# A change to a kernel

A Trainium2 kernel in raw Bass. Each change is traced through the code before it is run; then its result is given, and at the end why.

## The inputs

From the reference program:

~~~python
kernel_name = 'mk_vit_tower_postln_d1_tok_img768_r4_71e3e2'
~~~

The reference program's inputs, by name, type and shape:

~~~text
x: float32 [16, 3, 96, 96]
L0_tok_Wp: float32 [192, 768]
L0_tok_bp: float32 [192]
L0_attn_w_qkv: float32 [192, 2304]
L0_attn_w_out: float32 [768, 192]
L0_attn_b_out: float32 [192]
L0_ffn_Wqk: float32 [192, 384]
L0_ffn_bqk: float32 [384]
L0_ffn_Wv: float32 [3, 192, 64]
L0_ffn_bv: float32 [3, 64]
L0_ffn_conv_w: float32 [64, 1, 3]
L0_ffn_conv_b: float32 [64]
L0_ffn_glob: float32 [4, 64]
L0_ffn_pos_bias: float32 [64, 64]
L0_ffn_Wg1: float32 [192, 32]
L0_ffn_bg1: float32 [32]
L0_ffn_Wg2: float32 [32, 3]
L0_ffn_bg2: float32 [3]
L0_ffn_Wp: float32 [192, 192]
L0_ffn_bp: float32 [192]
~~~

## The kernel

This version passes the check below. Parts that the changes do not touch are left out, as marked.

~~~python
from contextlib import ExitStack
import concourse.bass as bass
from concourse import mybir
F32 = mybir.dt.float32
F32R = mybir.dt.float32r
BF16 = mybir.dt.bfloat16
ALU = mybir.AluOpType
ACT = mybir.ActivationFunctionType
AX = mybir.AxisListType
IMAGES, TOK, SLOT = 16, 36, 64
GROUPS, GI = 2, 8
GT = GI * TOK
DIM, NCH = 192, 2
DUP = 256
PATCH, PK = 768, 6
PAIRS, HD = 6, 64
SCALE = 0.125
WINDOW_SIDE = 32
NEG = -1.0e30
C_IDENT, C_CAUSAL, C_OUTSIDE, C_EPS, C_MEAN = 0, 128, 164, 165, 166
C_END = C_MEAN + 128
B_TOK, B_OUT, B_FFN, B_QK, B_CONVW, B_CONVB, B_G1 = 0, 2, 4, 6, 10, 13, 14
B_END = 15
F_GATE = 512
F_VAL = F_GATE + 128
F_PROJ = F_VAL + DIM
F_END = F_PROJ + DUP
X_PIECES = [slice(0, 1), slice(1, 2), slice(2, 4), slice(4, 6)]
X_LATER = [slice(0, 3), slice(3, 6)]
QK_PIECES = [slice(0, 1), slice(1, 2), slice(2, 4), slice(4, 6)]
WARM_UP = 20
TILE_IMAGES = [(0, 3), (3, 6), (6, 8)]
TILES = len(TILE_IMAGES)
ROWS = 3 * TOK
FV_TILES = [(0, 1), (2,)]
KEYS = TOK + 1
QK_RING = 3
ENTRIES = ([("attn", g, p) for g in range(GROUPS) for p in range(PAIRS)]
           + [("ffn", g, p) for g in range(GROUPS) for p in range(2)])
ENTRY_OF = {e: n for n, e in enumerate(ENTRIES)}
PE_ORDER = """
em 0, em 1, em 2, em 3, em 4, em 5, em 6, qk 0, em 7, em 8, em 9, qk 1, s 0, v 0 0, s 1, em 10, em 11
v 0 1, t 0, qk 2, v 0 2, s 2, t 1, qk 3, rows 0, s 3, pv 0, qk 4, v 1 0, t 2, qk 5, pv 1, s 4, v 1 1, pv 2
s 5, v 1 2, t 3, qk 6, pv 3, t 4, qk 7, s 6, t 5, pv 4, s 7, qk 8, pv 5, outa 0 0, outb 0 0, t 6, s 8
outa 0 1, outb 0 1, outa 0 2, outb 0 2, pv 6, qk 9, t 7, tr 0, s 9, qk 10, t 8, pv 7, s 10, gate 0, t 9
qk 11, fv 0 0, s 11, t 10, pv 8, pv 9, fv 0 1, lg 0, pv 10, t 11, outa 1 0, pv 11, outa 1 1, outb 1 0
outb 1 1, outa 1 2, outb 1 2, qk 12, tr 1, s 12, qk 13, gate 1, s 13, t 12, qk 14, lg 1, pv 12, t 13
fv 1 0, qk 15, pv 13, s 14, s 15, fv 1 1, res2 0 0, one2 0 0, out2 0 0, res2 0 1, one2 0 1, out2 0 1, t 14
res2 0 2, one2 0 2, out2 0 2, pv 14, t 15, tr2 0, res2 1 0, pv 15, res2 1 1, one2 1 0, one2 1 1, out2 1 0
out2 1 1, res2 1 2, one2 1 2, out2 1 2, tr2 1
"""
ACT_ORDER = """
xs 0, xs 1, xs 2, xs 3, xs 4, xs 5, wq 0, xs 6, xs 7, xs 8, hh 0, wq 1, xs 9, xs 10, cq 0, wv 0, cq 1
xs 11, wq 2, ex 0, ex 1, cv 0 0, wq 3, wq 4, cv 0 1, cq 2, sp 0, cv 0 2, hh 1, wq 5, sp 1, cq 3, ex 2
br 0, cq 4, oh 0, cv 1 0, wo 0, ex 3, oh 1, cq 5, sp 2, oh 2, ex 4, cv 1 1, cv 1 2, sp 3, cq 6, ex 5, sp 4
oh 3, cq 7, ex 6, oh 4, sp 5, cq 8, ex 7, oh 5, sp 6, rs 0 0, rs 0 1, wf 0, rs 0 2, ex 8, cq 9, oh 6, h1 0
sp 7, cq 10, ex 9, sp 8, cg 0, sp 9, ex 10, oh 7, cq 11, oh 8, ex 11, sp 10, oh 9, oh 10, sp 11, ge 0
oh 11, rs 1 0, rs 1 1, rs 1 2, cq 12, h1 1, ex 12, cq 13, cg 1, ex 13, sp 12, cq 14, ge 1, sp 13, oh 12
oh 13, cq 15, ex 14, ex 15, rs2 0 0, sp 14, rs2 0 1, rs2 0 2, sp 15, fin 0, oh 14, oh 15, rs2 1 0, rs2 1 1
rs2 1 2, fin 1
"""
DVE_ORDER = """
xs 0, xs 1, xs 2, xs 3, xs 4, xs 5, xs 6, hl 0, xs 7, xs 8, xs 9, wv 0, im 0, xs 10, sh 0, xs 11, sh 1
nm 0, nm 1, hl 1, sh 2, br 0, pm 0, nm 2, sh 3, ol 0, nm 3, ol 1, sh 4, sh 5, ol 2, nm 4, nm 5, sh 6, ol 3
nm 6, ol 4, sh 7, ol 5, st 0 0, nm 7, ap 0 0, st 0 1, sh 8, ap 0 1, st 0 2, ap 0 2, nm 8, h1 0, ol 6, sh 9
nm 9, sh 10, nm 10, ol 7, cf 0 0, sh 11, ol 8, nm 11, cf 0 1, ol 9, ol 10, gd 0, ol 11, st 1 0, st 1 1
ap 1 0, ap 1 1, st 1 2, ap 1 2, cn 12, h1 1, sh 12, nm 12, sh 13, nm 13, gd 1, cn 14, ol 12, ol 13, sh 14
cf 1 0, nm 14, sh 15, st2 0 0, cf 1 1, st2 0 1, nm 15, st2 0 2, ap2 0 0, ap2 0 1, ap2 0 2, ol 14, fin 0
ol 15, st2 1 0, st2 1 1, st2 1 2, ap2 1 0, ap2 1 1, ap2 1 2, fin 1
"""
def steps_of(order):
    return [(w[0], *map(int, w[1:])) for w in (t.split() for t in order.replace("\n", ",").split(",")) if w]
PE_STEPS, ACT_STEPS, DVE_STEPS = steps_of(PE_ORDER), steps_of(ACT_ORDER), steps_of(DVE_ORDER)
def vit_tower(nc, x_t, tok_w, w_qk, w_v, w_out, f_w, f_g2, f_bv, pos_bias, biases, consts, bf_consts, out_t):
    with ExitStack() as ctx:
        def sb(name, shape, dt=F32):
            return ctx.enter_context(nc.sbuf_tensor(name, shape, dt))
        def sem(name):
            return ctx.enter_context(nc.semaphore(name))
# ... lines 80 to 85 left out
        wqk_f = sb("wqk_f", [128, PAIRS, NCH, 256])
# ... lines 87 to 95 left out
        ffn_hi = sb("ffn_hi", [128, NCH, F_END], F32R)
# ... lines 97 to 116 left out
        qc_t = sb("qc_t", [HD, GI, TOK])
        v_t = [sb("v_t", [128, TILES, PATCH])[:],
               x_f[:].rearrange("p g k t -> p (g k t)")[:, 0:TILES * PATCH].rearrange("p (j d) -> p j d", d=PATCH)]
        fv_t = wv_f[:].rearrange("p c (j d) -> p (c j) d", d=DIM)
        d_t = sb("d_t", [128, 2, GI, KEYS])
        p_t = sb("p_t", [128, 2, GT])
        pt_t = sb("pt_t", [ROWS, 2, TILES, 2, 3, TOK])
        image_t = sb("image_t", [ROWS, 3])
        mx_t = sb("mx_t", [128, n_seq, GI])
        sm_t = sb("sm_t", [128, n_seq, 3, GI])
        o_hi = x_hi
        o_lo = x_lo
        y_hi, y_lo = (t[:].rearrange("p k d -> p (k d)")[:, 0:GROUPS * 2 * GT].rearrange(
            "p (g c t) -> p g c t", g=GROUPS, c=2) for t in (tw_hi, tw_lo))
        ones_f = sb("ones_f", [128, 128])
        ones_r = sb("ones_r", [128, ROWS], F32R)
        ident_r = sb("ident_r", [128, 128], F32R)
        diag = sb("diag", [128, 2, DIM])
        rows_r = sb("rows_r", [128, 2, DIM], F32R)
        ln_st = sb("ln_st", [ROWS, TILES, 6])
        ln_mv = sb("ln_mv", [ROWS, TILES, 2])
        ln_ln = sb("ln_ln", [ROWS, TILES, 1])
        ln_rs = sb("ln_rs", [ROWS, TILES, 1])
        g1_t = sb("g1_t", [33, GI, SLOT])
        conv_b = sb("conv_b", [HD, 1])
        spare = wqk_f[:].rearrange("p a c d -> p (a c d)")
        n_gm, n_gs = GROUPS * 5 * GI * 3, GROUPS * 6 * GI
        gm = spare[:, 0:n_gm].rearrange("p (g z i e) -> p g z i e", g=GROUPS, z=5, e=3)
        gs = spare[:, n_gm:n_gm + n_gs].rearrange("p (g z i) -> p g z i", g=GROUPS, z=6)
        tok_t = spare[0:ROWS, 1024:1024 + 256 * TILES].rearrange("p (t d) -> p t d", d=256)
        wgt = sb("wgt", [128, GROUPS, 2, GI])
        out_s = tw_f[:].rearrange("p k d -> p (k d)")[:, 0:GROUPS * NCH * GT].rearrange(
            "p (g c t) -> p g c t", g=GROUPS, c=NCH)
        proj = [ctx.enter_context(nc.psum_tensor(f"proj{i}", [128, 512], F32)) for i in range(3)]
        score = [ctx.enter_context(nc.psum_tensor(f"score{i}", [128, 512], F32)) for i in range(2)]
        trans = ctx.enter_context(nc.psum_tensor("trans", [128, TILES, 2, SLOT], F32))
        outp = [ctx.enter_context(nc.psum_tensor(f"outp{i}", [128, 512], F32)) for i in range(2)]
        embed_bank = [score, outp]
        ld_const, ld_wv, ld_wo, ld_ffn, ld_small = (sem(s) for s in ("ld_const", "ld_wv", "ld_wo", "ld_ffn", "ld_small"))
        ld_x = [[sem(f"ld_x{g}{n}") for n in range(len(pieces))] for g, pieces in enumerate((X_PIECES, X_LATER))]
        ld_tok = [sem(f"ld_tok{n}") for n in range(len(X_PIECES))]
        ld_qk = [sem(f"ld_qk{n}") for n in range(len(QK_PIECES))]
        ld_bias = sem("ld_bias")
        st_out, zeros_s = sem("st_out"), sem("zeros_s")
        zeroed, band_s = sem("zeroed"), sem("band_s")
        tok_hi, tok_lo, x_hi_s, x_lo_s = (sem(s) for s in ("tok_hi", "tok_lo", "x_hi_s", "x_lo_s"))
        qk_hi, qk_lo, wv_hi_s, wv_lo_s, wo_hi_s, wo_lo_s = (
            sem(s) for s in ("qk_hi", "qk_lo", "wv_hi_s", "wv_lo_s", "wo_hi_s", "wo_lo_s"))
        posmask_s, image_s, conv_b_s = sem("posmask_s"), sem("image_s"), sem("conv_b_s")
        ffn_hi_s, ffn_lo_s, h1_hi_s, h1_lo_s = (sem(s) for s in ("ffn_hi_s", "ffn_lo_s", "h1_hi_s", "h1_lo_s"))
        embedded = sem("embedded")
        h_hi_s, h_lo_s = sem("h_hi_s"), sem("h_lo_s")
        diag_s, ident_s, rows_hi_s, rows_s = (sem(s) for s in ("diag_s", "ident_s", "rows_hi_s", "rows_s"))
        projected, summed = sem("projected"), sem("summed")
        scored = sem("scored")
        transposed = sem("transposed")
        attended = sem("attended")
        q_s, k_s, taps_s = sem("q_s"), sem("k_s"), sem("taps_s")
        v_s = sem("v_s")
        shifted, exped, normed, split = (sem(s) for s in ("shifted", "exped", "normed", "split"))
        o_hi_s, o_lo_s = sem("o_hi_s"), sem("o_lo_s")
        var_s, log_s, rstd_s, tok_s = (sem(s) for s in ("var_s", "log_s", "rstd_s", "tok_s"))
        g1_s, gate_exp, gate_exp2, gated, conv_s, fv_s = (
            sem(s) for s in ("g1_s", "gate_exp", "gate_exp2", "gated", "conv_s", "fv_s"))
        gate_d, gate_g = sem("gate_d"), sem("gate_g")
        outs_a, outs_d = sem("outs_a"), sem("outs_d")
        dve_chain = sem("dve_chain")
        uses, freed_by, ready = {}, [], {}
        v_order = [w[1:] for w in ACT_STEPS if w[0] == "cv"]
        fv_order = [w[1:] for w in DVE_STEPS if w[0] == "cf"]
        norms = [(w[0][2:], w[1], w[2]) for w in DVE_STEPS if w[0] in ("ap", "ap2")]
        stats = [(w[0][2:], w[1], w[2]) for w in DVE_STEPS if w[0] in ("st", "st2")]
        turns = [(w[0][2:], w[1]) for w in PE_STEPS if w[0] in ("tr", "tr2")]
        sums = [(w[0][4:] if w[0] == "outb" else "2", w[1], w[2]) for w in PE_STEPS if w[0] in ("outb", "out2")]
        n_projected = 0
        def plan(kind, key, freed):
            nonlocal n_projected
            uses[(kind, key)] = len(freed_by)
            freed_by.append(freed)
            if kind not in ("out", "out2"):
                n_projected += 1
                ready[(kind, key)] = n_projected
        for w in PE_STEPS:
            kind, key = w[0], w[1:] if len(w) > 2 else w[1]
            if kind == "qk":
                plan("q", key, (q_s, key + 1) if ENTRIES[key][0::2] != ("ffn", 0) else (taps_s, ENTRIES[key][1] + 1))
                plan("k", key, (k_s, key + 1))
            elif kind == "v":
                for half in range(2):
                    plan("v", (*key, half), (v_s, 2 * v_order.index(key) + half + 1))
            elif kind == "outa":
                plan("out", key, (tok_s, norms.index(("", *key)) + 1))
            elif kind == "res2":
                plan("out2", key, (tok_s, norms.index(("2", *key)) + 1))
            elif kind == "tr":
                for c in range(NCH):
                    plan(kind, (key, c), (h1_lo_s, NCH * key + c + 1))
            elif kind == "tr2":
                plan(kind, (key, 0), (outs_a, key + 1))
                plan(kind, (key, 1), (outs_d, key + 1))
            elif kind == "rows":
                plan(kind, key, (rows_s, 1))
            elif kind == "gate":
                plan("g1", key, (g1_s, key + 1))
            elif kind == "fv":
                plan("fv", key, (fv_s, fv_order.index(key) + 1))
            elif kind == "lg":
                plan("lg", key, (gate_d, key + 1))
        def bank(kind, key):
            return proj[uses[(kind, key)] % 3]
        def hcols(t, g, c):
            return t[:, c, GT * g:GT * g + GT]
        def htile(h, c, g, t):
            first, last = TILE_IMAGES[t]
            return h[:, c, GT * g + TOK * first:GT * g + TOK * last]
        def by_image(ap):
            return ap.rearrange("p (i t) -> p i t", t=TOK)
        def by_key(n):
            width = KEYS if ENTRIES[n][0] == "attn" else TOK
            return score[n % 2][:, 0:GI * KEYS].rearrange("p (i t) -> p i t", t=KEYS), width
        def tile_rows(t):
            return TOK * (TILE_IMAGES[t][1] - TILE_IMAGES[t][0])
        def tile_cols(t):
            return slice(TOK * TILE_IMAGES[t][0], TOK * TILE_IMAGES[t][1])
        def piece_of(g, k):
            return [n for n, ks in enumerate((X_PIECES, X_LATER)[g]) if ks.start <= k < ks.stop][0]
        ZEROED = 8
        block = ctx.enter_context(nc.Block())
        @block.sync
        def _(sp):
            for n, ks in enumerate(X_PIECES):
                sp.dma_start(tw_f[:, ks], tok_w[:, ks]).then_inc(ld_tok[n], 16)
                sp.dma_start(x_f[:, 0, ks], x_t[:, 0, ks]).then_inc(ld_x[0][n], 16)
            sp.dma_start(bias[:], biases).then_inc(ld_bias, 16)
            sp.dma_start(wqk_f[:, QK_PIECES[0]], w_qk[:, QK_PIECES[0]]).then_inc(ld_qk[0], 16)
            sp.dma_start(x_f[:, 1, X_LATER[0]], x_t[:, 1, X_LATER[0]]).then_inc(ld_x[1][0], 16)
            sp.dma_start(wqk_f[:, QK_PIECES[1]], w_qk[:, QK_PIECES[1]]).then_inc(ld_qk[1], 16)
            sp.dma_start(x_f[:, 1, X_LATER[1]], x_t[:, 1, X_LATER[1]]).then_inc(ld_x[1][1], 16)
            sp.dma_start(bfc[:], bf_consts).then_inc(ld_const, 16)
            sp.dma_start(const[:], consts).then_inc(ld_const, 16)
            sp.dma_start(wv_f[:], w_v).then_inc(ld_wv, 16)
            for n in (2, 3):
                sp.dma_start(wqk_f[:, QK_PIECES[n]], w_qk[:, QK_PIECES[n]]).then_inc(ld_qk[n], 16)
            sp.dma_start(wo_f[:], w_out).then_inc(ld_wo, 16)
            sp.dma_start(ffn_f[:], f_w).then_inc(ld_ffn, 16)
            sp.dma_start(fg2_w[:], f_g2).then_inc(ld_small, 16)
            sp.dma_start(bv_all[:], f_bv).then_inc(ld_small, 16)
            sp.dma_start(posb[:], pos_bias).then_inc(ld_small, 16)
            for g in range(GROUPS):
                cols = slice(g * GT, (g + 1) * GT)
                sp.wait_ge(outs_a, g + 1)
                sp.dma_start(out_t[0:128, cols], out_s[:, g, 0]).then_inc(st_out, 16)
                sp.wait_ge(outs_d, g + 1)
                sp.dma_start(out_t[128:DIM, cols], out_s[0:64, g, 1]).then_inc(st_out, 16)
            sp.wait_ge(st_out, 32 * GROUPS)
        @block.gpsimd
        def _(pool):
            pool.memset(g1_t[:], 0.0).then_inc(zeroed, 1)
            pool.memset(ones_r[:].bitcast(F32), 0.0).then_inc(zeroed, 1)
            pool.memset(ones_f[:], 1.0).then_inc(zeroed, 1)
            pool.memset(k_t[:, :, :, TOK:KEYS], 0.0).then_inc(zeroed, 1)
            pool.memset(band[:], 0.0).then_inc(zeroed, 1)
            pool.wait_ge(zeroed, 5)
            pool.memset(g1_t[32:33], 1.0).then_inc(zeroed, 1)
            pool.memset(ones_r[0:1].bitcast(F32), 1.0).then_inc(zeroed, 1)
            pool.memset(ones_r[32:33].bitcast(F32), 1.0).then_inc(zeroed, 1)
            pool.wait_ge(zeroed, ZEROED)
            def lo_part(lo, hi, raw, done, before):
                nc.gpsimd.tensor_tensor(lo, raw[:, 0], hi[:, 0].bitcast(F32), ALU.subtract).then_inc(done, 1)
                pool.wait_ge(done, before + 1)
                nc.gpsimd.tensor_tensor(hi[64:128, 1], raw[64:128, 1], hi[64:128, 1].bitcast(F32),
                                        ALU.subtract).then_inc(done, 1)
                pool.wait_ge(done, before + 2)
            def pair_lo(p):
                pool.wait_ge(qk_hi, p + 1)
                lo_part(wqk_lo[:, p], wqk_hi[:, p], wqk_f[:, p], qk_lo, 2 * p)
            pair_lo(0)
            pool.wait_ge(ld_const, 32)
            nc.gpsimd.tensor_copy(band[:, 0:TOK], bfc[:, 128:128 + TOK]).then_inc(band_s, 1)
            pair_lo(1)
            pair_lo(2)
            pool.wait_ge(ld_bias, 16)
            for layer, col in enumerate((B_OUT, B_FFN)):
                for c, width in enumerate((128, 64)):
                    nc.gpsimd.tensor_tensor(diag[:, layer, 128 * c:128 * c + width], ident[:, 0:width],
                                            bias[:, col + c:col + c + 1].broadcast_to([128, width]),
                                            ALU.mult).then_inc(diag_s, 1)
            for p in range(3, PAIRS):
                pair_lo(p)
            pool.wait_ge(wo_hi_s, 1)
            nc.gpsimd.tensor_tensor(wo_lo[:], wo_f[:], wo_hi[:].bitcast(F32), ALU.subtract).then_inc(wo_lo_s, 1)
            pool.wait_ge(wo_lo_s, 1)
            pool.wait_ge(ffn_hi_s, 1)
            lo_part(ffn_lo[:], ffn_hi[:], ffn_f[:], ffn_lo_s, 0)
        @block.scalar
        def _(act):
            act.preload_act_table_set("natural_log_exp_and_others")
            def split_inputs(n):
                g, k = divmod(n, PK)
                if g == 0:
                    act.wait_ge(ld_tok[piece_of(0, k)], 16)
                    nc.scalar.activation(tw_hi[:, k], tw_f[:, k], ACT.Copy).then_inc(tok_hi, 1)
                act.wait_ge(ld_x[g][piece_of(g, k)], 16)
                nc.scalar.activation(x_hi[:, g, k], x_f[:, g, k], ACT.Copy).then_inc(x_hi_s, 1)
            def pair_weights(p):
                act.wait_ge(ld_qk[[n for n, ps in enumerate(QK_PIECES) if ps.start <= p < ps.stop][0]], 16)
                nc.scalar.activation(wqk_hi[:, p], wqk_f[:, p], ACT.Copy).then_inc(qk_hi, 1)
            def value_weights():
                act.wait_ge(ld_wv, 16)
                nc.scalar.activation(wv_hi[:], wv_f[:], ACT.Copy).then_inc(wv_hi_s, 1)
            def out_weights():
                act.wait_ge(ld_wo, 16)
                nc.scalar.activation(wo_hi[:], wo_f[:], ACT.Copy).then_inc(wo_hi_s, 1)
            def ffn_weights():
                act.wait_ge(ld_ffn, 16)
                nc.scalar.activation(ffn_hi[:], ffn_f[:], ACT.Copy).then_inc(ffn_hi_s, 1)
            def embedding_hi(g):
                act.wait_ge(ld_bias, 16)
                for m in range(NCH):
                    act.wait_ge(embedded, NCH * g + m + 1)
                    nc.scalar.activation(hcols(h_hi, g, m), embed_bank[g][m][:, 0:GT], ACT.Identity,
                                         bias=bias[:, B_TOK + m:B_TOK + m + 1]).then_inc(h_hi_s, 1)
            def copy_q_k(n):
# ... lines 340 to 347 left out
                if kind == "attn":
                    nc.scalar.activation(q_to, q, ACT.Copy).then_inc(q_s, 1)
                    act.wait_ge(projected, ready[("k", n)])
                    nc.scalar.activation(k_to, k, ACT.Copy).then_inc(k_s, 1)
                else:
                    col = B_QK + 2 * p
                    nc.scalar.activation(q_to, q, ACT.Identity, bias=bias[:, col:col + 1]).then_inc(q_s, 1)
                    if p == 0:
                        act.wait_ge(conv_b_s, 2)
                        if g:
                            act.wait_ge(scored, ENTRY_OF[("ffn", 0, 0)] + 1)
                        nc.scalar.activation(qc_t[:], by_image(q[0:HD]), ACT.Identity, bias=conv_b[:],
                                             scale=bias[0:HD, B_CONVW + 1:B_CONVW + 2]).then_inc(taps_s, 1)
                    act.wait_ge(projected, ready[("k", n)])
                    nc.scalar.activation(k_to, k, ACT.Identity, bias=bias[:, col + 1:col + 2]).then_inc(k_s, 1)
            def copy_values(g, j):
                rows = tile_rows(j)
                for half in range(2):
                    act.wait_ge(projected, ready[("v", (g, j, half))])
                    nc.scalar.activation(v_t[g][0:rows, j, 384 * half:384 * half + 384],
                                         bank("v", (g, j, half))[0:rows, 0:384], ACT.Copy).then_inc(v_s, 1)
            def exp_scores(n):
                s, width = by_key(n)
                act.wait_ge(shifted, n + 1)
                nc.scalar.activation(s[:, :, 0:width], d_t[:, n % 2, :, 0:width], ACT.Exp, scale=SCALE).then_inc(exped, 1)
            def split_transposed(n):
                act.wait_ge(transposed, n + 1)
                if n >= 2:
                    act.wait_ge(attended, n - 1)
                if n == 0:
                    act.wait_ge(image_s, 1)
                for i, tiles in enumerate((TILES, TILES, 2)):
                    nc.scalar.activation(pt_t[:, n % 2, 0:tiles, :, i], trans[0:ROWS, 0:tiles, :, 0:TOK], ACT.Copy,
                                         scale=image_t[:, i:i + 1]).then_inc(split, 1)
            def outputs_hi(n):
                kind, g, p = ENTRIES[n]
                act.wait_ge(attended, n + 1)
                dst = o_hi[:, g, p] if kind == "attn" else y_hi[:, g, p]
                nc.scalar.activation(dst, outp[n % 2][:, 0:GT], ACT.Copy).then_inc(o_hi_s, 1)
            def bias_rows(n):
                act.wait_ge(ld_const, 32)
                nc.scalar.activation(ident_r[:], ident, ACT.Copy).then_inc(ident_s, 1)
                act.wait_ge(projected, ready[("rows", n)])
                nc.scalar.activation(rows_r[:], bank("rows", n)[:, 0:2 * DIM].rearrange("p (l d) -> p l d", d=DIM),
                                     ACT.Copy).then_inc(rows_hi_s, 1)
            def inverse_deviation(layer, g, t):
                n = stats.index((layer, g, t))
                rows = tile_rows(t)
                act.wait_ge(var_s, n + 1)
                nc.scalar.activation(ln_ln[0:rows, t], ln_mv[0:rows, t, 1:2], ACT.Ln, bias=eps[0:rows]).then_inc(log_s, 1)
                act.wait_ge(log_s, n + 1)
                if n >= TILES:
                    act.wait_ge(tok_s, norms.index(stats[n - TILES]) + 1)
                nc.scalar.activation(ln_rs[0:rows, t], ln_ln[0:rows, t], ACT.Exp, scale=-0.5).then_inc(rstd_s, 1)
            def split_h1(g):
                for c in range(NCH):
                    act.wait_ge(projected, ready[("tr", (g, c))])
                    nc.scalar.activation(hcols(h_hi, g, c), bank("tr", (g, c))[:, 0:GT], ACT.Copy).then_inc(h1_hi_s, 1)
            def copy_result(g):
                act.wait_ge(projected, ready[("tr2", (g, 0))])
                nc.scalar.activation(out_s[:, g, 0], bank("tr2", (g, 0))[:, 0:GT], ACT.Copy).then_inc(outs_a, 1)
            def gate_hidden(g):
                act.wait_ge(projected, ready[("g1", g)])
                src = by_image(bank("g1", g)[0:32, 0:GT])
                act.wait_ge(zeroed, ZEROED)
                if g:
                    act.wait_ge(gate_d, g)
                nc.scalar.activation(g1_t[0:32, :, 0:TOK], src, ACT.Relu,
                                     bias=bias[0:32, B_G1:B_G1 + 1]).then_inc(g1_s, 1)
            def gate_exps(g):
                act.wait_ge(gate_d, g + 1)
                nc.scalar.activation(gm[:, g, 1], gm[:, g, 0], ACT.Exp).then_inc(gate_exp, 1)
                act.wait_ge(gate_g, g + 1)
                nc.scalar.activation(gm[:, g, 3], gm[:, g, 2], ACT.Exp).then_inc(gate_exp2, 1)
# ... lines 422 to 457 left out
        def _(dve):
            nc.vector.memset(zeros[:], 0.0).then_inc(zeros_s, 1)
            chain = [0]
            def link(ins):
                chain[0] += 1
                ins.then_inc(dve_chain, 1)
                dve.wait_ge(dve_chain, chain[0])
            def inputs_lo(n):
                g, k = divmod(n, PK)
                if g == 0:
                    dve.wait_ge(tok_hi, n + 1)
                    nc.vector.tensor_tensor(tw_lo[:, k], tw_f[:, k], tw_hi[:, k].bitcast(F32),
                                            ALU.subtract).then_inc(tok_lo, 1)
                dve.wait_ge(x_hi_s, n + 1)
                nc.vector.tensor_tensor(x_lo[:, g, k], x_f[:, g, k], x_hi[:, g, k].bitcast(F32),
                                        ALU.subtract).then_inc(x_lo_s, 1)
            def values_lo():
                dve.wait_ge(wv_hi_s, 1)
                nc.vector.tensor_tensor(wv_lo[:], wv_f[:, 0], wv_hi[:, 0].bitcast(F32),
                                        ALU.subtract).then_inc(wv_lo_s, 1)
                nc.vector.tensor_tensor(wv_hi[64:128, 1], wv_f[64:128, 1], wv_hi[64:128, 1].bitcast(F32),
                                        ALU.subtract).then_inc(wv_lo_s, 1)
            def embedding_lo(g):
                dve.wait_ge(ld_bias, 16)
                for m in range(NCH):
                    dve.wait_ge(h_hi_s, NCH * g + m + 1)
                    nc.vector.scalar_tensor_tensor(
                        out=hcols(h_lo, g, m), in0=embed_bank[g][m][:, 0:GT], scalar=bias[:, B_TOK + m:B_TOK + m + 1],
                        in1=hcols(h_hi, g, m).bitcast(F32), op0=ALU.add, op1=ALU.subtract).then_inc(h_lo_s, 1)
            def image_columns():
                dve.wait_ge(ld_const, 32)
                nc.vector.tensor_reduce(image_t[:], ident[0:ROWS, 0:ROWS].rearrange("p (i t) -> p i t", t=TOK), AX.X,
                                        ALU.add).then_inc(image_s, 1)
            def position_mask():
                dve.wait_ge(ld_small, 16 * 3)
                dve.wait_ge(ld_const, 32)
                nc.vector.scalar_tensor_tensor(out=posmask[:], in0=posb[:], scalar=1.0 / SCALE,
                                               in1=const[:, C_CAUSAL:C_CAUSAL + TOK], op0=ALU.mult,
                                               op1=ALU.add).then_inc(posmask_s, 1)
                dve.wait_ge(ld_bias, 16)
                nc.vector.tensor_tensor(conv_b[:], bias[0:HD, B_QK:B_QK + 1], bias[0:HD, B_CONVW + 1:B_CONVW + 2],
                                        ALU.mult).then_inc(conv_b_s, 1)
                dve.wait_ge(conv_b_s, 1)
                nc.vector.tensor_tensor(conv_b[:], conv_b[:], bias[0:HD, B_CONVB:B_CONVB + 1],
                                        ALU.add).then_inc(conv_b_s, 1)
            def bias_rows_lo(n):
                dve.wait_ge(rows_hi_s, 1)
                src = bank("rows", n)[32:64, 0:2 * DIM].rearrange("p (l d) -> p l d", d=DIM)
                nc.vector.tensor_tensor(rows_r[32:64], src, rows_r[32:64].bitcast(F32), ALU.subtract).then_inc(rows_s, 1)
            def shift_scores(n):
                s, width = by_key(n)
                dve.wait_ge(scored, n + 1)
                link(nc.vector.tensor_reduce(mx_t[:, n], s[:, :, 0:width], AX.X, ALU.max))
                if n >= 2:
                    dve.wait_ge(exped, n - 1)
                nc.vector.tensor_tensor(d_t[:, n % 2, :, 0:width], s[:, :, 0:width],
                                        mx_t[:, n].unsqueeze(2).broadcast_to([128, GI, width]),
                                        ALU.subtract).then_inc(shifted, 1)
            def normalise(n):
                kind, g, p = ENTRIES[n]
                e, width = by_key(n)
                dve.wait_ge(exped, n + 1)
                link(nc.vector.tensor_reduce(sm_t[:, n, 0], e[:, :, 0:TOK], AX.X, ALU.add))
                if kind == "attn":
                    link(nc.vector.scalar_tensor_tensor(out=sm_t[:, n, 1], in0=e[:, :, TOK], scalar=outside,
                                                        in1=sm_t[:, n, 0], op0=ALU.mult, op1=ALU.add))
                    link(nc.vector.reciprocal(sm_t[:, n, 2], sm_t[:, n, 1]))
                else:
                    link(nc.vector.reciprocal(sm_t[:, n, 1], sm_t[:, n, 0]))
                    dve.wait_ge(gated, 3 * g + 3)
                    link(nc.vector.tensor_tensor(sm_t[:, n, 2], sm_t[:, n, 1], wgt[:, g, p], ALU.mult))
                if n >= 2:
                    dve.wait_ge(transposed, n - 1)
                nc.vector.tensor_tensor(by_image(p_t[:, n % 2]), e[:, :, 0:TOK],
                                        sm_t[:, n, 2].unsqueeze(2).broadcast_to([128, GI, TOK]),
                                        ALU.mult).then_inc(normed, 1)
            def outputs_lo(n):
                kind, g, p = ENTRIES[n]
                dve.wait_ge(o_hi_s, n + 1)
                hi, lo = (o_hi[:, g, p], o_lo[:, g, p]) if kind == "attn" else (y_hi[:, g, p], y_lo[:, g, p])
                nc.vector.tensor_tensor(lo, outp[n % 2][:, 0:GT], hi.bitcast(F32), ALU.subtract).then_inc(o_lo_s, 1)
            def statistics(layer, g, t):
                n = stats.index((layer, g, t))
                rows = tile_rows(t)
                dve.wait_ge(summed, sums.index((layer, g, t)) + 1)
                link(nc.vector.bn_stats(ln_st[0:rows, t], bank("out" + layer, (g, t))[0:rows, 0:DIM]))
                if n >= TILES:
                    dve.wait_ge(log_s, n - TILES + 1)
                nc.vector.bn_aggr(ln_mv[0:rows, t], ln_st[0:rows, t]).then_inc(var_s, 1)
            def normalise_tokens(layer, g, t):
                rows = tile_rows(t)
                turn = turns.index((layer, g))
                dve.wait_ge(rstd_s, stats.index((layer, g, t)) + 1)
                if turn:
                    before, g0 = turns[turn - 1]
                    dve.wait_ge(projected, ready[("tr" + before, (g0, 1))])
                src = bank("out" + layer, (g, t))[0:rows, 0:DIM]
                mean, rstd = ln_mv[0:rows, t, 0:1], ln_rs[0:rows, t]
                ins = nc.vector.tensor_scalar(tok_t[0:rows, t, 0:DIM], src, mean, rstd, ALU.subtract, ALU.mult)
                if layer == "":
                    ins = nc.vector.tensor_scalar(tok_t[0:rows, t, DIM:256], src[:, 128:DIM], mean, rstd, ALU.subtract,
                                                  ALU.mult)
                ins.then_inc(tok_s, 1)
            def split_h1_lo(g):
                for c in range(NCH):
                    dve.wait_ge(h1_hi_s, NCH * g + c + 1)
                    nc.vector.tensor_tensor(hcols(h_lo, g, c), bank("tr", (g, c))[:, 0:GT],
                                            hcols(h_hi, g, c).bitcast(F32), ALU.subtract).then_inc(h1_lo_s, 1)
            def copy_result(g):
                dve.wait_ge(projected, ready[("tr2", (g, 1))])
                nc.vector.tensor_copy(out_s[0:64, g, 1], bank("tr2", (g, 1))[0:64, 0:GT]).then_inc(outs_d, 1)
            def expert_values(g, z):
                dve.wait_ge(ld_small, 16 * 3)
                dve.wait_ge(projected, ready[("fv", (g, z))])
                first, count, rows = FV_TILES[z][0], len(FV_TILES[z]), tile_rows(FV_TILES[z][0])
                src = bank("fv", (g, z))[0:rows, 0:count * DIM].rearrange("p (j d) -> p j d", d=DIM)
                nc.vector.tensor_tensor(fv_t[0:rows, TILES * g + first:TILES * g + first + count], src,
                                        bv_all[0:rows].unsqueeze(1).broadcast_to([rows, count, DIM]),
                                        ALU.add).then_inc(fv_s, 1)
            def convolve(n):
                g = ENTRIES[n][1]
                dve.wait_ge(q_s, n + 1)
                dve.wait_ge(taps_s, g + 1)
                q = by_image(q_t[0:HD, n % QK_RING])
                before, after = (bias[0:HD, B_CONVW + j:B_CONVW + j + 1] for j in (0, 2))
                link(nc.vector.scalar_tensor_tensor(out=qc_t[:, :, 1:TOK], in0=q[:, :, 0:TOK - 1], scalar=before,
                                                    in1=qc_t[:, :, 1:TOK], op0=ALU.mult, op1=ALU.add))
                nc.vector.scalar_tensor_tensor(out=qc_t[:, :, 0:TOK - 1], in0=q[:, :, 1:TOK], scalar=after,
                                               in1=qc_t[:, :, 0:TOK - 1], op0=ALU.mult, op1=ALU.add).then_inc(conv_s, 1)
            def gate(g):
                t = [gm[:, g, z] for z in range(5)]
# ... lines 589 to 617 left out
            for kind, *a in DVE_STEPS:
# ... lines 619 to 627 left out
                    position_mask()
                elif kind == "br":
                    bias_rows_lo(*a)
                elif kind == "sh":
                    shift_scores(*a)
                elif kind == "nm":
                    normalise(*a)
                elif kind == "ol":
                    outputs_lo(*a)
                elif kind in ("st", "st2"):
                    statistics(kind[2:], *a)
                elif kind in ("ap", "ap2"):
                    normalise_tokens(kind[2:], *a)
                elif kind == "h1":
                    split_h1_lo(*a)
                elif kind == "fin":
                    copy_result(*a)
                elif kind == "cf":
                    expert_values(*a)
                elif kind == "cn":
                    convolve(*a)
                elif kind == "gd":
                    gate(*a)
        @block.tensor
        def _(pe):
            def take(kind, key):
                n = uses[(kind, key)]
                if n >= 3:
                    pe.wait_ge(*freed_by[n - 3])
                return proj[n % 3]
# ... lines 658 to 662 left out
            def embed(n):
                g, k = divmod(n, PK)
                if g == 0:
                    pe.wait_ge(tok_lo, n + 1)
                pe.wait_ge(x_lo_s, n + 1)
                for m in range(NCH):
                    cols = slice(128 * m, 128 * m + 128)
                    for z, (a, b) in enumerate(((tw_hi, x_hi), (tw_hi, x_lo), (tw_lo, x_hi))):
                        ins = nc.tensor.matmul(embed_bank[g][m][:, 0:GT], a[:, k, cols], b[:, g, k],
                                               start=(k == 0 and z == 0), stop=(k == PK - 1 and z == 2))
                    if k == PK - 1:
                        ins.then_inc(embedded, 1)
            def project_qk(n):
# ... lines 676 to 693 left out
                for b, c in zip(banks, cols):
                    nc.tensor.matmul(b, w_hi[:, 0, c], hcols(h_lo, g, 0), start=False, stop=False)
                    nc.tensor.matmul(b, w_hi[:, 1, c], hcols(h_lo, g, 1), start=False, stop=True).then_inc(projected, 1)
            def token_rows(out, w_hi, w_lo, g, j):
                ops = [(w_hi[:, 0], h_hi, 0), (w_lo, h_hi, 0), (w_hi[:, 1], h_hi, 1), (w_hi[:, 0], h_lo, 0),
                       (w_hi[:, 1], h_lo, 1)]
                for n, (w, h, c) in enumerate(ops):
                    ins = nc.tensor.matmul(out, htile(h, c, g, j), w, start=(n == 0), stop=(n == len(ops) - 1))
                return ins
            def values(g, j):
                pe.wait_ge(wv_lo_s, 2)
                pe.wait_ge(h_lo_s, NCH * g + NCH)
                for half in range(2):
                    b = take("v", (g, j, half))
                    cols = slice(384 * half, 384 * half + 384)
                    token_rows(b[0:tile_rows(j), 0:384], wv_hi[:, :, cols], wv_lo[:, cols], g, j).then_inc(projected, 1)
            def expert_values(g, z):
                pe.wait_ge(h1_lo_s, NCH * g + NCH)
                pe.wait_ge(ffn_lo_s, 2)
                b = take("fv", (g, z))
                cols = slice(F_VAL, F_VAL + DIM)
                for n, j in enumerate(FV_TILES[z]):
                    ins = token_rows(b[0:tile_rows(j), DIM * n:DIM * n + DIM], ffn_hi[:, :, cols], ffn_lo[:, cols], g, j)
                ins.then_inc(projected, 1)
            def gate_hidden(g):
                pe.wait_ge(h1_lo_s, NCH * g + NCH)
                pe.wait_ge(ffn_lo_s, 2)
                b = take("g1", g)[:, 0:GT]
                c = slice(F_GATE, F_GATE + 128)
                for n, (w, h, k) in enumerate(((ffn_hi[:, 0, c], h_hi, 0), (ffn_lo[:, c], h_hi, 0),
                                               (ffn_hi[:, 1, c], h_hi, 1), (ffn_hi[:, 0, c], h_lo, 0),
                                               (ffn_hi[:, 1, c], h_lo, 1))):
                    ins = nc.tensor.matmul(b, w, hcols(h, g, k), start=(n == 0), stop=(n == 4))
                ins.then_inc(projected, 1)
            def logits(g):
                b = take("lg", g)
                pe.wait_ge(ld_small, 16 * 3)
                pe.wait_ge(g1_s, g + 1)
                for im in range(GI):
                    for h in range(2):
                        ins = nc.tensor.matmul(b[SLOT * h:SLOT * h + SLOT, 3 * im:3 * im + 3], g1_t[:, im], fg2_w[:],
                                               start=True, stop=True)
                ins.then_inc(projected, 1)
# ... lines 737 to 765 left out
            def transposes(n):
                if n >= 1:
                    pe.wait_ge(split, 3 * n)
                pe.wait_ge(normed, n + 1)
                for j in range(TILES):
                    ins = nc.tensor.transpose(trans[0:tile_rows(j), j].rearrange("p h s -> p (h s)"),
                                              p_t[:, n % 2, tile_cols(j)], ident)
                ins.then_inc(transposed, 1)
            def outputs(n):
# ... lines 775 to 779 left out
                if kind == "attn":
                    pe.wait_ge(v_s, 2 * max(v_order.index((g, j)) + 1 for j in range(TILES)))
                else:
                    pe.wait_ge(fv_s, max(fv_order.index((g, z)) + 1 for z in range(2)))
                pe.wait_ge(split, 3 * n + 3)
                val = v_t[g] if kind == "attn" else fv_t[:, TILES * g:TILES * g + TILES]
# ... lines 786 to 793 left out
            def bias_rows(n):
                b = take("rows", n)
                pe.wait_ge(diag_s, 4)
                nc.tensor.matmul(b[:, 0:2 * DIM], ones_f[:], diag[:].rearrange("p l d -> p (l d)"), start=True,
                                 stop=True).then_inc(projected, 1)
            def residual(b, g, t, layer):
                rows = tile_rows(t)
                pe.wait_ge(rows_s, 1)
                nc.tensor.matmul(b[0:rows, 0:DIM], ones_r[:, 0:rows], rows_r[:, layer], start=True, stop=False,
                                 skip_group_check=True)
                for c, width in enumerate((128, 64)):
                    for part in (h_hi, h_lo):
                        nc.tensor.matmul(b[0:rows, 128 * c:128 * c + width], htile(part, c, g, t), ident_r[:, 0:width],
                                         start=False, stop=False, skip_group_check=True)
            def add_pair(b, g, t, p):
                rows, cols, n = tile_rows(t), tile_cols(t), ENTRY_OF[("attn", g, p)]
                pe.wait_ge(o_hi_s, n + 1)
                nc.tensor.matmul(b[0:rows, 0:DIM], o_hi[:, g, p, cols], wo_hi[:, p, 0:DIM], start=False, stop=False,
                                 skip_group_check=True)
                nc.tensor.matmul(b[0:rows, 0:DIM], o_hi[:, g, p, cols], wo_lo[:, p, 0:DIM], start=False, stop=False,
                                 skip_group_check=True)
                pe.wait_ge(o_lo_s, n + 1)
                return nc.tensor.matmul(b[0:rows, 0:DIM], o_lo[:, g, p, cols], wo_hi[:, p, 0:DIM], start=False,
                                        stop=(p == PAIRS - 1), skip_group_check=True)
            def project_out(g, t):
                pe.wait_ge(wo_lo_s, 1)
                b = take("out", (g, t))
                residual(b, g, t, 0)
                for p in range(PAIRS - 1):
                    add_pair(b, g, t, p)
            def project_out_last(g, t):
                add_pair(bank("out", (g, t)), g, t, PAIRS - 1).then_inc(summed, 1)
            def expert_residual(g, t):
                residual(take("out2", (g, t)), g, t, 1)
            def project_experts(g, t, c):
                b, n = bank("out2", (g, t)), ENTRY_OF[("ffn", g, c)]
                rows, cols, w = tile_rows(t), tile_cols(t), slice(F_PROJ, F_PROJ + DIM)
                pe.wait_ge(o_hi_s, n + 1)
                nc.tensor.matmul(b[0:rows, 0:DIM], y_hi[:, g, c, cols], ffn_hi[:, c, w], start=False, stop=False,
                                 skip_group_check=True)
                if c == 0:
                    nc.tensor.matmul(b[0:rows, 0:DIM], y_hi[:, g, c, cols], ffn_lo[:, w], start=False, stop=False,
                                     skip_group_check=True)
                pe.wait_ge(o_lo_s, n + 1)
                ins = nc.tensor.matmul(b[0:rows, 0:DIM], y_lo[:, g, c, cols], ffn_hi[:, c, w], start=False,
                                       stop=(c == 1), skip_group_check=True)
                if c == 1:
                    ins.then_inc(summed, 1)
            def to_features(layer, g):
                b = [take("tr" + layer, (g, c)) for c in range(NCH)]
                for t in range(TILES):
                    rows, cols = tile_rows(t), tile_cols(t)
                    pe.wait_ge(tok_s, norms.index((layer, g, t)) + 1)
                    for c in range(NCH):
                        width = 64 if c and layer else 128
                        ins = nc.tensor.transpose(b[c][0:width, cols], tok_t[0:rows, t, 128 * c:128 * c + width],
                                                  ident[0:rows, 0:rows])
                        if t == TILES - 1:
                            ins.then_inc(projected, 1)
# ... lines 853 to 885 left out
def kernel(**inputs):
# ... lines 887 to 938 left out
    args = [nc.dram_tensor(k, a.shape, mybir.dt.from_np(a.dtype), kind="ExternalInput").ap() for k, a in arrays.items()]
    out = nc.dram_tensor("out_t", (DIM, IMAGES * TOK), F32, kind="ExternalOutput").ap()
# ... lines 941 to 944 left out
~~~

## The check

Each version is built for the chip and then run in the instruction-level simulator with its race detector on. The run must end, and the outputs must be finite and agree with the reference within bounds. A version can fail by a data race, a semaphore race, a deadlock, NaN or inf, wrong values, a read of memory that it has not written, or a refusal by the build. The simulator fills memory that was never written with NaN and refuses most reads of bytes that still belong to an earlier tile. The race detector takes semaphore waits and drains, with what follows from them, as order. Queue order serves between TensorE's matmuls and transposes, except in the row-tile case below; on another engine it does not order a compute instruction's write after an earlier compute instruction's read, whatever the distance. It also counts as data races, when nothing orders them, two engines on one PSUM bank and 32-partition quadrant, reads included; two matmuls from different row tiles of one tiling mode into one bank and quadrant; and two Pool instructions in which different Q7 cores both read or both write the same 16 partitions, the cores being counted from each operand's start partition. A wait on an engine's compute instruction covers its earlier compute instructions. Most reads of SBUF or PSUM bytes last written under another tensor's name are refused, padding included.

## Change 1, to the kernel above

~~~diff
--- before.py
+++ after.py
@@ -34,6 +34,7 @@
 ROWS = 3 * TOK
 FV_TILES = [(0, 1), (2,)]
 KEYS = TOK + 1
+TOKEN_SUM = 0
 QK_RING = 3
 ENTRIES = ([("attn", g, p) for g in range(GROUPS) for p in range(PAIRS)]
            + [("ffn", g, p) for g in range(GROUPS) for p in range(2)])
@@ -45,9 +46,9 @@
 outa 0 1, outb 0 1, outa 0 2, outb 0 2, pv 6, qk 9, t 7, tr 0, s 9, qk 10, t 8, pv 7, s 10, gate 0, t 9
 qk 11, fv 0 0, s 11, t 10, pv 8, pv 9, fv 0 1, lg 0, pv 10, t 11, outa 1 0, pv 11, outa 1 1, outb 1 0
 outb 1 1, outa 1 2, outb 1 2, qk 12, tr 1, s 12, qk 13, gate 1, s 13, t 12, qk 14, lg 1, pv 12, t 13
-fv 1 0, qk 15, pv 13, s 14, s 15, fv 1 1, res2 0 0, one2 0 0, out2 0 0, res2 0 1, one2 0 1, out2 0 1, t 14
-res2 0 2, one2 0 2, out2 0 2, pv 14, t 15, tr2 0, res2 1 0, pv 15, res2 1 1, one2 1 0, one2 1 1, out2 1 0
-out2 1 1, res2 1 2, one2 1 2, out2 1 2, tr2 1
+fv 1 0, qk 15, pv 13, s 14, s 15, fv 1 1, one2 0 0, out2 0 0, one2 0 1, out2 0 1, t 14, one2 0 2, out2 0 2
+pv 14, t 15, tr2 0, res2 1 0, pv 15, res2 1 1, one2 1 0, one2 1 1, out2 1 0, out2 1 1, res2 1 2, one2 1 2
+out2 1 2, tr2 1
 """
 ACT_ORDER = """
 xs 0, xs 1, xs 2, xs 3, xs 4, xs 5, wq 0, xs 6, xs 7, xs 8, hh 0, wq 1, xs 9, xs 10, cq 0, wv 0, cq 1
@@ -65,8 +66,8 @@
 nm 6, ol 4, sh 7, ol 5, st 0 0, nm 7, ap 0 0, st 0 1, sh 8, ap 0 1, st 0 2, ap 0 2, nm 8, h1 0, ol 6, sh 9
 nm 9, sh 10, nm 10, ol 7, cf 0 0, sh 11, ol 8, nm 11, cf 0 1, ol 9, ol 10, gd 0, ol 11, st 1 0, st 1 1
 ap 1 0, ap 1 1, st 1 2, ap 1 2, cn 12, h1 1, sh 12, nm 12, sh 13, nm 13, gd 1, cn 14, ol 12, ol 13, sh 14
-cf 1 0, nm 14, sh 15, st2 0 0, cf 1 1, st2 0 1, nm 15, st2 0 2, ap2 0 0, ap2 0 1, ap2 0 2, ol 14, fin 0
-ol 15, st2 1 0, st2 1 1, st2 1 2, ap2 1 0, ap2 1 1, ap2 1 2, fin 1
+cf 1 0, nm 14, sh 15, ad2 0 0, st2 0 0, cf 1 1, ad2 0 1, st2 0 1, nm 15, ad2 0 2, st2 0 2, ap2 0 0
+ap2 0 1, ap2 0 2, ol 14, fin 0, ol 15, st2 1 0, st2 1 1, st2 1 2, ap2 1 0, ap2 1 1, ap2 1 2, fin 1
 """
 def steps_of(order):
     return [(w[0], *map(int, w[1:])) for w in (t.split() for t in order.replace("\n", ",").split(",")) if w]
@@ -133,6 +134,8 @@
         ident_r = sb("ident_r", [128, 128], F32R)
         diag = sb("diag", [128, 2, DIM])
         rows_r = sb("rows_r", [128, 2, DIM], F32R)
+        rows_ffn = sb("rows_ffn", [ROWS, DIM])
+        tok_b = sb("tok_b", [ROWS, TILES, DIM])
         ln_st = sb("ln_st", [ROWS, TILES, 6])
         ln_mv = sb("ln_mv", [ROWS, TILES, 2])
         ln_ln = sb("ln_ln", [ROWS, TILES, 1])
@@ -175,6 +178,7 @@
         v_s = sem("v_s")
         shifted, exped, normed, split = (sem(s) for s in ("shifted", "exped", "normed", "split"))
         o_hi_s, o_lo_s = sem("o_hi_s"), sem("o_lo_s")
+        rows_ffn_s, tok_b_s, added = sem("rows_ffn_s"), sem("tok_b_s"), sem("added")
         var_s, log_s, rstd_s, tok_s = (sem(s) for s in ("var_s", "log_s", "rstd_s", "tok_s"))
         g1_s, gate_exp, gate_exp2, gated, conv_s, fv_s = (
             sem(s) for s in ("g1_s", "gate_exp", "gate_exp2", "gated", "conv_s", "fv_s"))
@@ -186,6 +190,7 @@
         fv_order = [w[1:] for w in DVE_STEPS if w[0] == "cf"]
         norms = [(w[0][2:], w[1], w[2]) for w in DVE_STEPS if w[0] in ("ap", "ap2")]
         stats = [(w[0][2:], w[1], w[2]) for w in DVE_STEPS if w[0] in ("st", "st2")]
+        adds = [w[1:] for w in DVE_STEPS if w[0] == "ad2"]
         turns = [(w[0][2:], w[1]) for w in PE_STEPS if w[0] in ("tr", "tr2")]
         sums = [(w[0][4:] if w[0] == "outb" else "2", w[1], w[2]) for w in PE_STEPS if w[0] in ("outb", "out2")]
         n_projected = 0
@@ -206,6 +211,8 @@
                     plan("v", (*key, half), (v_s, 2 * v_order.index(key) + half + 1))
             elif kind == "outa":
                 plan("out", key, (tok_s, norms.index(("", *key)) + 1))
+            elif kind == "one2" and key[0] == TOKEN_SUM:
+                plan("out2", key, (added, adds.index(key) + 1))
             elif kind == "res2":
                 plan("out2", key, (tok_s, norms.index(("2", *key)) + 1))
             elif kind == "tr":
@@ -234,6 +241,10 @@
         def by_key(n):
             width = KEYS if ENTRIES[n][0] == "attn" else TOK
             return score[n % 2][:, 0:GI * KEYS].rearrange("p (i t) -> p i t", t=KEYS), width
+        def token_sum(layer, g):
+            return layer == "2" and g == TOKEN_SUM
+        def to_norm(layer, g, t):
+            return tok_b[:, t] if token_sum(layer, g) else bank("out" + layer, (g, t))
         def tile_rows(t):
             return TOK * (TILE_IMAGES[t][1] - TILE_IMAGES[t][0])
         def tile_cols(t):
@@ -308,6 +319,12 @@
             pool.wait_ge(wo_lo_s, 1)
             pool.wait_ge(ffn_hi_s, 1)
             lo_part(ffn_lo[:], ffn_hi[:], ffn_f[:], ffn_lo_s, 0)
+            pool.wait_ge(rows_ffn_s, 1)
+            for t in range(TILES):
+                rows = tile_rows(t)
+                pool.wait_ge(tok_s, norms.index(("", TOKEN_SUM, t)) + 1)
+                nc.gpsimd.tensor_tensor(tok_b[0:rows, t], tok_t[0:rows, t, 0:DIM], rows_ffn[0:rows],
+                                        ALU.add).then_inc(tok_b_s, 1)
         @block.scalar
         def _(act):
             act.preload_act_table_set("natural_log_exp_and_others")
@@ -388,6 +405,7 @@
                 act.wait_ge(ld_const, 32)
                 nc.scalar.activation(ident_r[:], ident, ACT.Copy).then_inc(ident_s, 1)
                 act.wait_ge(projected, ready[("rows", n)])
+                nc.scalar.activation(rows_ffn[:], bank("rows", n)[0:ROWS, DIM:2 * DIM], ACT.Copy).then_inc(rows_ffn_s, 1)
                 nc.scalar.activation(rows_r[:], bank("rows", n)[:, 0:2 * DIM].rearrange("p (l d) -> p l d", d=DIM),
                                      ACT.Copy).then_inc(rows_hi_s, 1)
             def inverse_deviation(layer, g, t):
@@ -502,6 +520,7 @@
                                         ALU.add).then_inc(conv_b_s, 1)
             def bias_rows_lo(n):
                 dve.wait_ge(rows_hi_s, 1)
+                dve.wait_ge(rows_ffn_s, 1)
                 src = bank("rows", n)[32:64, 0:2 * DIM].rearrange("p (l d) -> p l d", d=DIM)
                 nc.vector.tensor_tensor(rows_r[32:64], src, rows_r[32:64].bitcast(F32), ALU.subtract).then_inc(rows_s, 1)
             def shift_scores(n):
@@ -536,11 +555,19 @@
                 dve.wait_ge(o_hi_s, n + 1)
                 hi, lo = (o_hi[:, g, p], o_lo[:, g, p]) if kind == "attn" else (y_hi[:, g, p], y_lo[:, g, p])
                 nc.vector.tensor_tensor(lo, outp[n % 2][:, 0:GT], hi.bitcast(F32), ALU.subtract).then_inc(o_lo_s, 1)
+            def add_tokens(g, t):
+                rows = tile_rows(t)
+                dve.wait_ge(summed, sums.index(("2", g, t)) + 1)
+                dve.wait_ge(tok_b_s, t + 1)
+                link(nc.vector.tensor_tensor(tok_b[0:rows, t], bank("out2", (g, t))[0:rows, 0:DIM], tok_b[0:rows, t],
+                                             ALU.add))
+                dve.sem_inc(added, 1)
             def statistics(layer, g, t):
                 n = stats.index((layer, g, t))
                 rows = tile_rows(t)
-                dve.wait_ge(summed, sums.index((layer, g, t)) + 1)
-                link(nc.vector.bn_stats(ln_st[0:rows, t], bank("out" + layer, (g, t))[0:rows, 0:DIM]))
+                if not token_sum(layer, g):
+                    dve.wait_ge(summed, sums.index((layer, g, t)) + 1)
+                link(nc.vector.bn_stats(ln_st[0:rows, t], to_norm(layer, g, t)[0:rows, 0:DIM]))
                 if n >= TILES:
                     dve.wait_ge(log_s, n - TILES + 1)
                 nc.vector.bn_aggr(ln_mv[0:rows, t], ln_st[0:rows, t]).then_inc(var_s, 1)
@@ -551,7 +578,9 @@
                 if turn:
                     before, g0 = turns[turn - 1]
                     dve.wait_ge(projected, ready[("tr" + before, (g0, 1))])
-                src = bank("out" + layer, (g, t))[0:rows, 0:DIM]
+                if turn and turns[turn - 1] == ("", TOKEN_SUM):
+                    dve.wait_ge(tok_b_s, t + 1)
+                src = to_norm(layer, g, t)[0:rows, 0:DIM]
                 mean, rstd = ln_mv[0:rows, t, 0:1], ln_rs[0:rows, t]
                 ins = nc.vector.tensor_scalar(tok_t[0:rows, t, 0:DIM], src, mean, rstd, ALU.subtract, ALU.mult)
                 if layer == "":
@@ -634,6 +663,8 @@
                     normalise(*a)
                 elif kind == "ol":
                     outputs_lo(*a)
+                elif kind == "ad2":
+                    add_tokens(*a)
                 elif kind in ("st", "st2"):
                     statistics(kind[2:], *a)
                 elif kind in ("ap", "ap2"):
@@ -826,10 +857,11 @@
             def expert_residual(g, t):
                 residual(take("out2", (g, t)), g, t, 1)
             def project_experts(g, t, c):
-                b, n = bank("out2", (g, t)), ENTRY_OF[("ffn", g, c)]
+                first = c == 0 and g == TOKEN_SUM
+                b, n = take("out2", (g, t)) if first else bank("out2", (g, t)), ENTRY_OF[("ffn", g, c)]
                 rows, cols, w = tile_rows(t), tile_cols(t), slice(F_PROJ, F_PROJ + DIM)
                 pe.wait_ge(o_hi_s, n + 1)
-                nc.tensor.matmul(b[0:rows, 0:DIM], y_hi[:, g, c, cols], ffn_hi[:, c, w], start=False, stop=False,
+                nc.tensor.matmul(b[0:rows, 0:DIM], y_hi[:, g, c, cols], ffn_hi[:, c, w], start=first, stop=False,
                                  skip_group_check=True)
                 if c == 0:
                     nc.tensor.matmul(b[0:rows, 0:DIM], y_hi[:, g, c, cols], ffn_lo[:, w], start=False, stop=False,
~~~

### Trace

1. Inventory of the diff.
- `TOKEN_SUM = 0` names group 0.
- `PE_ORDER` loses `res2 0 0`, `res2 0 1`, `res2 0 2`.
- `DVE_ORDER` gains `ad2 0 t` before each `st2 0 t`.
- New SBUF tensors are `rows_ffn` [108, 192] and `tok_b` [108, 3, 192]. New semaphores are `rows_ffn_s`, `tok_b_s`, `added`.
- `adds` and a `plan` branch give `out2 (0,t)` a slot at `one2`.
- `token_sum` and `to_norm` choose between `tok_b` and the bank.
- Pool gains three adds. ACT gains a copy of the bias rows. DVE gains a wait in `bias_rows_lo`, the function `add_tokens`, a changed source in `statistics` and `normalise_tokens`, and a wait on `tok_b_s`.
- `project_experts` takes the bank and uses `start=first`.

2. Does the slot sequence stay aligned? Formerly `res2 0 t` stood directly before `one2 0 t`, so each slot keeps its number. `plan("out2", ...)` leaves `n_projected` alone, so every `ready` value stands. For `one2 1 t`, `key[0]` is 1 and no branch matches; the bank is still planned at `res2 1 t`. `key` is `w[1:]`, the same tuple kind as in `adds`, giving values 1, 2, 3. `take` is called once per t, under `c == 0`. The dispatch of `one2` is left out, but `sums` counts `out2` and `summed` is raised at `c == 1`, which fits `one2` being c = 0.

3. Bank reuse. Let a be the slot of `fv (1,0)`. Then q 15 = a+1, k 15 = a+2, `fv (1,1)` = a+3, out2 (0,0..2) = a+4..a+6, tr2 0 = a+7 and a+8, `res2 1 0` = a+9. The takes at a+7, a+8, a+9 wait for `added` 1, 2, 3. Is the bank read after its `added`? `statistics` and `normalise_tokens` go through `to_norm`, which returns `tok_b[:, t]` for layer "2", group 0. The sole reader is the add. Its `link` waits for completion through `dve_chain`, and only then is `dve.sem_inc(added, 1)` issued. A sequencer increment does not by itself signal completion of an engine instruction, by the Trainium skill's PSUM page, but the preceding wait on the add's own increment supplies it. All three increments come from DVE in order.

4. Accumulation in the bank. For t = 0 the first matmul has 108 rows and columns 0:192, with `start=True`; the `ffn_lo` one and those of c = 1 have `start=False` over the same region. For t = 2 there are 72 rows. The Trainium skill's PSUM page says that the first flag clears the bits of the bank in the quadrants written: four for 108 rows, three for 72. The later matmuls cover the same rows and columns, so stale q, k or `fv` data is overwritten, not added. For group 1 `first` is false and `residual` still starts the group.

5. Are the values equal to the removed residual? `residual` added layer 1's bias row plus h1 through the identity. `split_h1` copies transposed `tok_t` without scale or bias, so h1 equals `tok_t[..., 0:192]` to the precision of hi plus lo. `ones_f` times `diag` puts the bias in every row of the rows bank, so `[0:ROWS, DIM:2*DIM]` is layer 1's bias on 108 rows. Pool forms `tok_t + rows_ffn`, and DVE adds the expert product. The sums agree.

6. ACT copy of the rows bank. It follows `act.wait_ge(projected, ready[("rows", n)])`, so PE has finished. DVE reads after `rows_hi_s` and `rows_ffn_s`, so the two engines do not meet there. PE reuses the slot after `(rows_s, 1)`, which follows that DVE read. Pool reads `rows_ffn` after `rows_ffn_s`.

7. Pool reading `tok_t`. `norms` begins ("",0,0), ("",0,1), ("",0,2), so Pool waits for `tok_s` 1, 2, 3; the increment is on the second `tensor_scalar`, whose wait covers the first one. Could `ap 1 t` overwrite `tok_t[:, t]` early? `turns` is ("",0), ("",1), ("2",0), ("2",1); for ("",1), `turns[0] == ("", TOKEN_SUM)` holds and DVE waits for `tok_b_s` t+1. By `ap2 0 t` DVE has already passed that wait. `tok_t` is a view of `wqk_f` at columns 1024 to 1791, clear of `gm` and `gs` (0 to 335), and the write carries the same tensor name.

8. Pool neighbours. The last `lo_part` writes partitions 64:128 with cores counted from 64, which would clash with adds starting at 0. It ends in `pool.wait_ge(done, before + 2)`, before any add. The adds themselves all start at partition 0, so each core keeps its own partitions, and they touch separate t. Operands are SBUF only, as GpSimd requires, and all are [rows, 192].

9. DVE on `tok_b`. `add_tokens` waits for `summed` and `tok_b_s` t+1; one input is PSUM, one SBUF, and the output coincides exactly with the SBUF input. `bn_stats` reads after the linked wait, and so does the later `tensor_scalar`; nobody writes `tok_b` afterwards. Dropping `summed` in `statistics` loses nothing, since the add holds that wait. `ln_st` reuse against an earlier `bn_aggr` read is covered too, since the linked wait on the add covers earlier DVE work.

10. Deadlock on the new order? `ad2 0 0` needs out2 (0,0), hence `fv 1 1`, whose take needs `cf 1 0`, which is earlier. `one2 0 0` needs `o_hi_s` 13, and out2 needs 14; `oh 12` and `oh 13` are earlier on ACT. Out2 (0,2) needs `fv_s` 4 from `cf 1 1`, placed before `ad2 0 1`; `t 14` needs `nm 14`, also earlier. `ad2 0 2` follows `nm 15`, which needs `t 13` only. ACT's `rs2 0 0` follows `st2 0 0`; `sp 14` then frees `t 15`. Tr2 0 finds `added` 1 and 2, then `tok_s`; `res2 1 0` finds 3. `res2 1 1` and `res2 1 2` need `outs_a` and `outs_d` from `fin 0`, where DVE first needs `ol 14`, fed by `oh 14` after ACT's own `fin 0`. That chain advances. Could Pool stall `ap 1 t`? It needs only `rows_ffn_s` and `tok_s` up to 3, all earlier.

11. Removed blocks and space. `res2 0 t` took along only a wait for `rows_s`, already passed in `outa`. `ffn_hi` and `ffn_lo` were awaited by `gate` and `fv` on the same engine. Growth is 768 + 2304 = 3072 bytes per partition; the total cannot be formed because allocations are left out.

12. Weighing. No fault was found. The riskiest access is Pool's late read of `tok_t` against `ap 1 t`, closed by `dve.wait_ge(tok_b_s, t + 1)`. Next comes early release of the banks, closed by the linked wait before `added`. Residual doubt lies in space and in the form of `sem_inc`. The forecast is a pass.

Verdict before the run: it passes the check (chance of passing: 89 in 100).

### Result

The version passed the check.

## Why change 1 passed

A near version failed with a data race:

~~~text
RaceCondition: Single-core race (core 0)
WRITE(wqk_f) without proper synchronization with prior op READ(wqk_f) which is Pool instruction #34, but this WRITE is only synchronized with Pool instructions through #33.
Prior Instruction I-143 :  PL TensorTensor wait:S[tok_s]>=1 out=[dt.float32@tok_b_set:[[576, 108], [1, 192]]] in=[dt.float32@wqk_f_set+1024:[[3072, 108], [1, 192]], dt.float32@rows_ffn_set:[[192, 108], [1, 192]]] op=AluOpType.add  update:S[tok_b_s]++1
[cut]
~~~

From that version to this one:

~~~diff
--- before.py
+++ after.py
@@ -579,6 +579,6 @@
                     before, g0 = turns[turn - 1]
                     dve.wait_ge(projected, ready[("tr" + before, (g0, 1))])
-                if layer and t == 0:
-                    dve.wait_ge(tok_b_s, TILES)
+                if turn and turns[turn - 1] == ("", TOKEN_SUM):
+                    dve.wait_ge(tok_b_s, t + 1)
                 src = to_norm(layer, g, t)[0:rows, 0:DIM]
                 mean, rstd = ln_mv[0:rows, t, 0:1], ln_rs[0:rows, t]
~~~

The weak point is `tok_t`. Pool's added `tensor_tensor` reads `tok_t[0:rows, t, 0:DIM]` late in its queue, and `ap 1 t` on DVE rewrites the same slice. Before this change only PE read `tok_t`, and the wait on `ready[("tr" + before, (g0, 1))]` covered that. It says nothing about Pool.

In this version, `turns` is ("",0), ("",1), ("2",0), ("2",1), so for ("",1) the test `turns[turn - 1] == ("", TOKEN_SUM)` is true and DVE waits for `tok_b_s` 1, 2, 3 before the three tiles.

The near version tested `if layer and t == 0`. For `ap 1 t` the layer is the empty string, so no wait was issued; it came only for layer "2", one turn too late. Its message shows I-143, the Pool add with `wait:S[tok_s]>=1` and `update:S[tok_b_s]++1`, reading `wqk_f_set+1024`, which is tile 0 of `tok_t`. The printed part names the tensor but not the writing instruction. By the code it is that of `ap 1 0`: `ap 0 0` is what `tok_s` 1 stands for, and `ap2 0 0` has the near version's wait. The message says that the write was ordered with Pool only through #33, while the read is #34.

The rule comes from the message: a write must be synchronized with a prior read on another engine. Bank reuse is held separately by the linked wait before `dve.sem_inc(added, 1)`.

The trace in hindsight. The forecast was right. Step 7 decided it: it found Pool's read of `tok_t`, evaluated the condition for ("",1) and closed the risk with the wait that the near version lacked there; step 12 ranked it first.

Step 10 has two false claims. "which needs `t 13` only": `normalise(15)` also waits for `exped` 16 and `gated` 6. "It needs only `rows_ffn_s` and `tok_s` up to 3": Pool's queue first passes other waits, among them `wo_hi_s` and `ffn_hi_s`; `wo 0` and `wf 0` stand before `rs 1 0` on ACT, so the conclusion survives.

Steps 2 and 10 rested partly on left-out lines: the `one2` dispatch, and `outputs` and `scores`. The pass settles the doubts about space and `sem_inc` for build and simulator; a chip run is not run.

To carry over. When another engine gains a late read of a reused buffer, find the very next writer of each slice and evaluate the guarding condition for that writer's actual arguments, an empty-string layer included.
